# A change to a kernel

A Trainium2 kernel in Tile for eight cores. Each change is traced through the code before it is run; then its result is given, and at the end why.

## The inputs

From the reference program:

~~~python
kernel_name = 'mk_decoder_preln_d1_seqx_r8_0d26a7'
~~~

The reference program's inputs, by name, type and shape, before any split over the cores:

~~~text
x: bfloat16 [4, 256, 256]
ctx_1024: bfloat16 [4, 256, 128]
L0_attn_q_w: bfloat16 [256, 256]
L0_attn_q_b: bfloat16 [256]
L0_attn_k_w: bfloat16 [256, 256]
L0_attn_k_b: bfloat16 [256]
L0_attn_v_w: bfloat16 [256, 256]
L0_attn_v_b: bfloat16 [256]
L0_attn_o_w: bfloat16 [256, 256]
L0_attn_o_b: bfloat16 [256]
L0_xattn_Wq: bfloat16 [128, 128]
L0_xattn_bq: bfloat16 [128]
L0_xattn_Wk: bfloat16 [128, 128]
L0_xattn_bk: bfloat16 [128]
L0_ffn_W1: bfloat16 [1024, 256]
L0_ffn_W2: bfloat16 [256, 1024]
L0_ffn_W3: bfloat16 [1024, 256]
~~~

## The kernel

This version passes the check below.

~~~python
import ml_dtypes
import numpy as np
import concourse.bass as bass
from concourse import mybir
BF = mybir.dt.bfloat16
F32 = mybir.dt.float32
ALU = mybir.AluOpType
ACT = mybir.ActivationFunctionType
AX = mybir.AxisListType
ENG = mybir.EngineType
CORES = ("core_a", "core_b", "hbm")
def input_shard_spec():
    return {
        "x": (("core_a", "core_b"), None, None),
        "ctx_1024": (("core_a", "core_b"), None, None),
        "L0_ffn_W1": (CORES, None),
        "L0_ffn_W3": (CORES, None),
        "L0_ffn_W2": (CORES, None),
    }
def _hadamard(n):
    h = np.ones((1, 1), np.float32)
    while h.shape[0] < n:
        h = np.block([[h, h], [h, -h]])
    return h
def _signs():
    h8 = _hadamard(8)
    s = np.zeros((32, 4, 2, 8, 32), np.float32)
    for d in range(32):
        for jj in range(4):
            for jl in range(2):
                s[d, jj, jl, :, d] = h8[:, 2 * jj + jl]
    return s.reshape(128, 512)
def kernel(tc, ins, outs):
    nc = tc.nc
    out = outs[0]
    bf = ml_dtypes.bfloat16
    c1_np = np.concatenate([np.eye(128), np.kron(np.eye(8), np.ones((16, 16)))], axis=1).astype(bf)
    c2_np = np.concatenate([_hadamard(128) / 32.0, _signs()], axis=1).astype(bf)
    c3_np = np.zeros((128, 2, 257), np.float32)
    for m in range(2):
        c3_np[:, m, m * 128 : (m + 1) * 128] = np.eye(128)
    c3_np[:, :, 0:256] -= 1.0 / 256
    c3_np[:, :, 256] = 1.0 / 256
    c1_dram = nc.inline_tensor(c1_np, name="c1")
    c2_dram = nc.inline_tensor(c2_np, name="c2")
    c3_dram = nc.inline_tensor(c3_np.astype(bf), name="c3")
    V, S, T, G = nc.vector, nc.scalar, nc.tensor, nc.gpsimd
    def row(ap):
        return ap.rearrange("(a d) -> a d", a=1)
    with (
        tc.sbuf_pool(name="sb", bufs=1) as sb,
        tc.psum_pool(name="pm", bufs=4) as p_m,
        tc.psum_pool(name="pw", bufs=2) as p_w,
        tc.psum_pool(name="pe", bufs=1) as p_e,
        tc.psum_pool(name="pf", bufs=1) as p_f,
        tc.manual_schedule(engines={ENG.PE, ENG.Activation, ENG.DVE, ENG.Pool}),
    ):
        def ps(pool, shape, dtype=F32):
            return pool.tile(shape, dtype, name="bank", tag="bank")
        def tile(name, shape, dtype=BF):
            return sb.tile(shape, dtype, name=name)
        w13a = tile("w13a", [128, 8, 2, 2, 128])
        w2a = tile("w2a", [128, 8, 256])
        every = tile("every", [128, 8, 256])
        xb = tile("xb", [128, 2, 256])
        wkT = tile("wkT", [128, 2, 256])
        wvT = tile("wvT", [128, 2, 256])
        wqT = tile("wqT", [128, 2, 256])
        won = tile("won", [128, 2, 256])
        wqn = tile("wqn", [128, 2, 256])
        c1 = tile("c1s", [128, 256])
        c2 = tile("c2s", [128, 640])
        cx = tile("cx", [128, 2, 128])
        wxq = tile("wxq", [128, 128])
        wxk = tile("wxk", [128, 128])
        cI = tile("cI", [128, 2, 257])
        w13s = tile("w13s", [128, 2, 2, 128])
        w2n = tile("w2n", [128, 256])
        SP = nc.sync
        half = T.snap(T.partition_id() % 2)
        SP.dma_start(out=xb[:], in_=ins["x"][0].rearrange("(h p) d -> p h d", p=128))
        S.dma_start(out=c1[:], in_=c1_dram[:, :])
        SP.dma_start(out=cx[:], in_=ins["ctx_1024"][0].rearrange("(h p) c -> p h c", p=128))
        SP.dma_start_transpose(out=wkT[:], in_=ins["L0_attn_k_w"][:, :])
        SP.dma_start_transpose(out=wvT[:], in_=ins["L0_attn_v_w"][:, :])
        SP.dma_start_transpose(out=w13s[:, 0], in_=ins["L0_ffn_W1"][:, :])
        SP.dma_start_transpose(out=w13s[:, 1], in_=ins["L0_ffn_W3"][:, :])
        ident, mask = c1[:, 0:128], c1[:, 128:256]
        had, sgn = c2[:, 0:128], c2[:, 128:640].rearrange("p (l f) -> p l f", l=2)
        S.preload_act_table_set("natural_log_exp_and_others")
        S.dma_start(out=wqn[:], in_=ins["L0_attn_q_w"].rearrange("(c p) i -> p c i", p=128))
        dum = tile("dum", [128, 256])
        kb = tile("kb", [128, 256])
        vb = tile("vb", [128, 256])
        qb = tile("qb", [128, 256])
        ob = tile("ob", [128, 256])
        obcol = tile("obcol", [128, 2])
        nmean = tile("nmean", [128, 257])
        bq = tile("bq", [128, 1])
        ones2 = tile("ones2", [128, 128])
        vext = tile("vext", [128, 2, 2, 129])
        for z in (dum, kb, vb, qb, ob):
            V.memset(z[:], 0.0)
            if z is kb or z is qb:
                V.memset(z[0:2, :], 1.0)
        V.memset(ones2[:], 0.0)
        V.memset(ones2[0:2, :], 1.0)
        V.memset(nmean[:, 0:256], -1.0 / 256)
        V.memset(nmean[:, 256:257], 1.0 / 256)
        V.memset(vext[:, :, :, 128:129], 1.0)
        G.dma_start(out=wxq[:], in_=ins["L0_xattn_Wq"][:, :])
        G.dma_start(out=wxk[:], in_=ins["L0_xattn_Wk"][:, :])
        G.dma_start(out=bq[:], in_=ins["L0_xattn_bq"].rearrange("(d a) -> d a", a=1))
        G.dma_start(out=kb[0:1, :], in_=row(ins["L0_attn_k_b"]))
        G.dma_start(out=vb[0:1, :], in_=row(ins["L0_attn_v_b"]))
        G.dma_start(out=qb[0:1, :], in_=row(ins["L0_attn_q_b"]))
        G.dma_start(out=cI[:], in_=c3_dram[:, :, :])
        G.dma_start(out=won[:], in_=ins["L0_attn_o_w"].rearrange("(c p) i -> p c i", p=128))
        G.dma_start(out=obcol[:], in_=ins["L0_attn_o_b"].rearrange("(j d) -> d j", d=128))
        G.dma_start(out=ob[0:1, :], in_=row(ins["L0_attn_o_b"]))
        G.dma_start(out=w2n[:], in_=ins["L0_ffn_W2"].rearrange("d (j f) -> (d j) f", j=4))
        G.dma_start(out=c2[:], in_=c2_dram[:, :])
        pdum = ps(p_f, [128, 256])
        def warm(n):
            for _ in range(n):
                T.matmul(pdum[:], dum[:, 0:128], dum[:], start=True, stop=True)
        warm(10)
        st = tile("st", [128, 2, 6], F32)
        mv = tile("mv", [128, 2, 2], F32)
        rs = tile("rs", [128, 2], F32)
        xn = tile("xn", [128, 2, 256])
        xc = tile("xc", [128, 2, 257])
        xnT = tile("xnT", [128, 2, 2, 128])
        ctxT = tile("ctxT", [128, 256])
        mm_ = tile("mm", [128, 128])
        u_ = tile("u", [128, 1], F32)
        rT = tile("rT", [128, 256])
        woTc = tile("woTc", [128, 2, 257])
        kp = tile("kp", [128, 2, 256])
        ek = tile("ek", [128, 2, 256], F32)
        qp = tile("qp", [128, 2, 128])
        eq = tile("eq", [128, 2, 128], F32)
        ksum = tile("ksum", [128, 2], F32)
        mx = tile("mx", [128, 2], F32)
        sm = tile("sm", [128, 2], F32)
        pr = tile("pr", [128, 2, 256])
        dgs = tile("dgs", [128, 2, 257])
        aT = tile("aT", [128, 2, 257])
        def rstd1(h):
            S.activation(out=rs[:, h : h + 1], in_=mv[:, h, 1:2], func=ACT.Ln, bias=1e-5)
            S.activation(out=rs[:, h : h + 1], in_=rs[:, h : h + 1], func=ACT.Exp, scale=-0.5)
        def norm(h):
            V.tensor_scalar(
                out=xn[:, h, :], in0=xb[:, h, :], scalar1=mv[:, h, 0:1], scalar2=rs[:, h : h + 1],
                op0=ALU.subtract, op1=ALU.mult,
            )
        def center(h):
            V.tensor_scalar(out=xc[:, h, 0:256], in0=xb[:, h, :], scalar1=mv[:, h, 0:1], scalar2=None, op0=ALU.subtract)
        def t_x(h):
            p_ = ps(p_m, [128, 2, 128], BF)
            for c in range(2):
                T.transpose(p_[:, c, :], xn[:, h, c * 128 : (c + 1) * 128], ident)
            V.tensor_copy(out=xnT[:, h], in_=p_[:])
        for h in range(2):
            V.bn_stats(out=st[:, h, :], in_=xb[:, h, :])
            V.bn_aggr(out=mv[:, h, :], in_=st[:, h, :])
            rstd1(h)
        pcx = ps(p_w, [128, 256], BF)
        for h in range(2):
            T.transpose(pcx[:, h * 128 : (h + 1) * 128], cx[:, h, :], ident)
        pM = ps(p_e, [128, 129])
        T.matmul(pM[:, 0:128], wxq[:], wxk[:], start=True, stop=True)
        S.copy(out=ctxT[:], in_=pcx[:])
        S.copy(out=mm_[:], in_=pM[:, 0:128])
        pwq = ps(p_w, [128, 2, 256], BF)
        for c in range(2):
            for j in range(2):
                T.transpose(pwq[:, c, j * 128 : (j + 1) * 128], wqn[:, j, c * 128 : (c + 1) * 128], ident)
        S.copy(out=wqT[:], in_=pwq[:])
        norm(0)
        center(0)
        norm(1)
        t_x(0)
        center(1)
        t_x(1)
        V.tensor_copy(out=xc[:, :, 256], in_=mv[:, :, 0])
        def proj(p_, h, w, bias):
            for c in range(2):
                T.matmul(p_[:], xnT[:, h, c, :], w[:, c, :], start=(c == 0), stop=False)
            T.matmul(p_[:], ones2[:], bias[:], start=False, stop=True)
        def elu_relu(e, p):
            S.activation(out=e, in_=p, func=ACT.Relu, scale=-1.0, bias=1.0)
        def elu_exp(e):
            S.activation(out=e, in_=e, func=ACT.Exp, scale=-1.0)
        def elu_max(o, e, p):
            V.tensor_tensor(out=o, in0=e, in1=p, op=ALU.max)
        def v_out(h):
            S.copy(out=vext[:, h, :, 0:128], in_=pv[h][:].rearrange("p (c e) -> p c e", c=2))
        pk_ = [ps(p_m, [128, 256]) for _ in range(2)]
        pv = [ps(p_m, [128, 256]) for _ in range(2)]
        proj(pk_[0], 0, wkT, kb)
        proj(pk_[1], 1, wkT, kb)
        T.matmul(pM[:, 128:129], wxk[:], bq[:], start=True, stop=True)
        V.tensor_copy(out=u_[:], in_=pM[:, 128:129])
        pR = ps(p_w, [128, 256])
        T.matmul(pR[:], mm_[:], ctxT[:], start=True, stop=True)
        elu_relu(ek[:, 0, :], pk_[0][:])
        elu_exp(ek[:, 0, :])
        V.tensor_scalar(out=ek[:, 1, :], in0=pk_[1][:], scalar1=1.0, scalar2=None, op0=ALU.min)
        V.tensor_scalar(out=rT[:], in0=pR[:], scalar1=u_[:], scalar2=None, op0=ALU.add)
        proj(pv[0], 0, wvT, vb)
        proj(pv[1], 1, wvT, vb)
        pen = ps(p_e, [128, 2, 256])
        pq = ps(p_f, [128, 2, 128])
        xnTf = xnT[:].rearrange("p h c t -> p (h c t)")
        for j in range(2):
            T.matmul(pq[:, j, :], qb[:, j * 128 : (j + 1) * 128], ones2[:], start=True, stop=False)
            for c in range(2):
                T.matmul(
                    pq[:, j, :], wqT[:, c, j * 128 : (j + 1) * 128], xnTf[:, bass.ds(half * 256 + c * 128, 128)],
                    start=False, stop=(c == 1),
                )
        for m in range(2):
            T.matmul(pen[:, m, :], rT[:, m * 128 : (m + 1) * 128], ctxT[:], start=True, stop=True)
        S.activation(out=ek[:, 1, :], in_=ek[:, 1, :], func=ACT.Exp, bias=-1.0)
        v_out(0)
        v_out(1)
        elu_max(kp[:, 0, :], ek[:, 0, :], pk_[0][:])
        elu_max(kp[:, 1, :], ek[:, 1, :], pk_[1][:])
        elu_relu(eq[:], pq[:])
        elu_exp(eq[:])
        def rowmax(m):
            V.tensor_reduce(out=mx[:, m : m + 1], in_=pen[:, m, :], axis=AX.X, op=ALU.max, negate=True)
        def softmax_exp(m):
            S.activation(out=pr[:, m, :], in_=pen[:, m, :], func=ACT.Exp, bias=mx[:, m : m + 1], accum_out=sm[:, m : m + 1])
        cc_ctx = tc.collective(
            replica_groups=[list(range(8))], shared_outs=[w13a[:], w2a[:], every[:]], sems=6
        )
        cc = cc_ctx.__enter__()
        inc13 = cc.remote_dma_broadcast_einops(
            w13a[:].rearrange("p r w c h -> p r (w c h)"), w13s[:].rearrange("p w c h -> p (w c h)"),
            remote_sem=cc.sems[0], repeat="R p f -> S p R f",
        )
        kvbd = tile("kvbd", [128, 2, 128])
        kz = tile("kz", [128, 2, 128])
        an = tile("an", [128, 2, 128])
        rz = tile("rz", [128, 2, 128], F32)
        w2u = tile("w2u", [128, 256])
        w2s = tile("w2s", [128, 256])
        pk = ps(p_m, [128, 2, 129])
        for c in range(2):
            for h in range(2):
                T.matmul(pk[:, c, :], kp[:, h, c * 128 : (c + 1) * 128], vext[:, h, c, :], start=(h == 0), stop=(h == 1))
        rowmax(0)
        V.tensor_copy(out=ksum[:], in_=pk[:, :, 128])
        for c in range(2):
            S.activation(out=kz[:, c, :], in_=mask, func=ACT.Copy, scale=ksum[:, c : c + 1])
        rowmax(1)
        softmax_exp(0)
        elu_max(qp[:], eq[:], pq[:])
        V.tensor_tensor(out=kvbd[:], in0=pk[:, :, 0:128], in1=mask.unsqueeze(1).to_broadcast([128, 2, 128]), op=ALU.mult)
        pwo = [ps(p_w, [128, 257]) for _ in range(2)]
        for c in range(2):
            for j in range(2):
                T.matmul(pwo[c][:], won[:, j, c * 128 : (c + 1) * 128], cI[:, j, :], start=(j == 0), stop=(j == 1))
        xcf = xc[:].rearrange("p h d -> p (h d)")
        p1 = ps(p_m, [128, 257])
        for c in range(2):
            T.matmul(p1[:], obcol[:, c : c + 1].to_broadcast([128, 128]), nmean[:], start=(c == 0), stop=False)
        T.matmul(p1[:], ident, xcf[:, bass.ds(half * 257, 257)], start=False, stop=False)
        T.matmul(p1[:, 0:256], ones2[:], ob[:], start=False, stop=False)
        pz = ps(p_m, [128, 2, 128])
        for c in range(2):
            T.matmul(pz[:, c, :], kz[:, c, :], qp[:, c, :], start=True, stop=True)
        for c in range(2):
            S.activation(out=rz[:, c, :], in_=pz[:, c, :], func=ACT.Ln, bias=1e-6)
        for c in range(2):
            S.activation(out=rz[:, c, :], in_=rz[:, c, :], func=ACT.Exp, scale=-1.0)
        softmax_exp(1)
        for c in range(2):
            V.tensor_copy(out=woTc[:, c, :], in_=pwo[c][:])
        pa = ps(p_m, [128, 2, 128])
        for c in range(2):
            T.matmul(pa[:, c, :], kvbd[:, c, :], qp[:, c, :], start=True, stop=True)
        p1T = ps(p_m, [128, 2, 128])
        for j in range(2):
            T.matmul(p1T[:, j, :], xcf[:, bass.ds(half * 257 + j * 128, 128)], ident, start=(j == 0), stop=False)
            T.matmul(p1T[:, j, :], ob[:, j * 128 : (j + 1) * 128], ones2[:], start=False, stop=False)
            for c in range(2):
                T.matmul(p1T[:, j, :], nmean[:, 0:128], obcol[:, c : c + 1].to_broadcast([128, 128]), start=False, stop=False)
        for c in range(2):
            V.tensor_tensor(out=an[:, c, :], in0=pa[:, c, :], in1=rz[:, c, :], op=ALU.mult)
        V.reciprocal(out=sm[:], in_=sm[:])
        for m in range(2):
            V.tensor_scalar(out=dgs[:, m, :], in0=cI[:, m, :], scalar1=sm[:, m : m + 1], scalar2=None, op0=ALU.mult)
        for c in range(2):
            T.matmul(p1[:], an[:, c, :], woTc[:, c, :], start=False, stop=(c == 1))
        for c in range(2):
            for j in range(2):
                T.matmul(p1T[:, j, :], woTc[:, c, j * 128 : (j + 1) * 128], an[:, c, :], start=False, stop=(j == 1 and c == 1))
        pat = []
        for n in range(2):
            pat.append(ps((p_e, p_w)[n], [128, 257]))
            for m in range(2):
                T.matmul(pat[n][:], pr[:, m, n * 128 : (n + 1) * 128], dgs[:, m, :], start=(m == 0), stop=(m == 1))
        pu = ps(p_w, [128, 256])
        for l in range(2):
            T.matmul(pu[:], w2n[:, l * 128 : (l + 1) * 128], sgn[:, l, :], start=(l == 0), stop=(l == 1))
        x1T = tile("x1T", [128, 2, 128])
        x1 = tile("x1", [128, 257], F32)
        st2 = tile("st2", [128, 6], F32)
        mv2 = tile("mv2", [128, 2], F32)
        rs2 = tile("rs2", [128, 1], F32)
        m2 = tile("m2", [128, 1], F32)
        S.copy(out=x1T[:], in_=p1T[:])
        S.copy(out=aT[:, 0, :], in_=pat[0][:])
        V.bn_stats(out=st2[:], in_=p1[:, 0:256])
        V.tensor_copy(out=aT[:, 1, :], in_=pat[1][:])
        V.bn_aggr(out=mv2[:], in_=st2[:])
        S.activation(out=rs2[:], in_=mv2[:, 1:2], func=ACT.Ln, bias=1e-5)
        S.activation(out=rs2[:], in_=rs2[:], func=ACT.Exp, scale=-0.5)
        V.tensor_copy(out=x1[:], in_=p1[:])
        S.copy(out=w2u[:], in_=pu[:])
        py = ps(p_m, [128, 257])
        for c in range(2):
            T.matmul(py[:], x1T[:, c, :], aT[:, c, :], start=(c == 0), stop=(c == 1))
        pv2 = ps(p_w, [128, 256])
        T.matmul(pv2[:], had, w2u[:], start=True, stop=True)
        S.copy(out=w2s[:], in_=pv2[:])
        inc2 = cc.remote_dma_broadcast_einops(w2a[:], w2s[:], remote_sem=cc.sems[1], repeat="R p f -> S p R f")
        x2 = tile("x2", [128, 256])
        x2r = tile("x2r", [128, 256], F32)
        V.scalar_tensor_tensor(out=x2[:], in0=py[:, 0:256], scalar=rs2[:], in1=x1[:, 0:256], op0=ALU.mult, op1=ALU.add)
        st3 = tile("st3", [128, 6], F32)
        mv3 = tile("mv3", [128, 2], F32)
        rs3 = tile("rs3", [128, 1], F32)
        rs3b = tile("rs3b", [128, 1])
        x2T = tile("x2T", [128, 2, 128])
        x3T = tile("x3T", [128, 2, 128])
        p3 = ps(p_e, [128, 2, 128], BF)
        for c in range(2):
            T.transpose(p3[:, c, :], x2[:, c * 128 : (c + 1) * 128], ident)
        S.copy(out=x2T[:], in_=p3[:])
        V.bn_stats(out=st3[:], in_=x2[:])
        V.bn_aggr(out=mv3[:], in_=st3[:])
        S.activation(out=rs3[:], in_=mv3[:, 1:2], func=ACT.Ln, bias=1e-5)
        S.activation(out=rs3b[:], in_=rs3[:], func=ACT.Exp, scale=-0.5)
        S.preload_act_table_set("silu_and_others")
        V.scalar_tensor_tensor(out=m2[:], in0=py[:, 256:257], scalar=rs2[:], in1=x1[:, 256:257], op0=ALU.mult, op1=ALU.add)
        V.tensor_scalar(out=x2r[:], in0=x2[:], scalar1=m2[:], scalar2=None, op0=ALU.add)
        cc.wait_inc(cc.sems[0], inc13, acquire=[w13a[:]])
        cc.wait_inc(cc.sems[1], inc2, acquire=[w2a[:]])
        gs = tile("gs", [128, 8, 128])
        hT = tile("hT", [128, 8, 128])
        def up(dst, w, j, src):
            for c in range(2):
                T.matmul(dst, w13a[:, j, w, c, :], src[:, c, :], start=(c == 0), stop=(c == 1))
        pl = [ps(p_w, [128, 4, 128]) for _ in range(2)]
        for j in range(3):
            up(pl[j // 4][:, j % 4, :], 1, j, x2T)
        prs = ps(p_e, [128, 128])
        T.matmul(prs[:], rs3b[:].to_broadcast([128, 128]), ident, start=True, stop=True)
        V.tensor_tensor(out=x3T[:], in0=x2T[:], in1=prs[:].unsqueeze(1).to_broadcast([128, 2, 128]), op=ALU.mult)
        V.tensor_copy(out=rs3[:], in_=rs3b[:])
        for j in range(3, 8):
            up(pl[j // 4][:, j % 4, :], 1, j, x2T)
        ls = tile("ls", [128, 6, 128])
        V.tensor_copy(out=ls[:, 0:4, :], in_=pl[0][:])
        V.tensor_copy(out=ls[:, 4:6, :], in_=pl[1][:, 0:2, :])
        pf = ps(p_f, [128, 256])
        def down(j):
            T.matmul(
                pf[:].rearrange("p (r d) -> p r d", r=8), hT[:, j, :], w2a[:, :, j * 32 : (j + 1) * 32],
                start=(j == 0), stop=(j == 7),
            )
        for b, n in ((0, 2), (2, 2), (4, 2), (6, 1), (7, 1)):
            pg = ps(p_m if b < 7 else p_e, [128, n, 128])
            for i in range(n):
                up(pg[:, i, :], 0, b + i, x3T)
            S.activation(out=gs[:, b : b + n, :], in_=pg[:], func=ACT.Silu)
            V.tensor_tensor(
                out=hT[:, b : b + n, :], in0=ls[:, b : b + n, :] if b < 6 else pl[1][:, b - 4 : b - 4 + n, :],
                in1=gs[:, b : b + n, :], op=ALU.mult,
            )
        for j in range(8):
            down(j)
        xf = tile("xf", [128, 256])
        V.scalar_tensor_tensor(out=xf[:], in0=pf[:], scalar=rs3[:], in1=x2r[:], op0=ALU.mult, op1=ALU.add)
        pieces = [slice(0, 16), slice(16, 48), slice(48, 96), slice(96, 128)]
        incs = [
            cc.remote_dma_broadcast_einops(every[p], xf[p], remote_sem=cc.sems[2 + k], repeat="R p f -> S p R f")
            for k, p in enumerate(pieces)
        ]
        for k, p in enumerate(pieces):
            cc.wait_inc(cc.sems[2 + k], incs[k], acquire=[every[p]])
        cc_ctx.__exit__(None, None, None)
        for k, p in enumerate(pieces):
            SP.dma_start(out=out.rearrange("b (h p) d -> p (b h) d", p=128)[p], in_=every[p])
~~~

## The check

Each version is built for the chip and then run in the instruction-level simulator with its race detector on. The run must end, and the outputs must be finite and agree with the reference within bounds. A version can fail by a data race, a semaphore race, a deadlock, NaN or inf, wrong values, a read of memory that it has not written, or a refusal by the build. The simulator fills memory that was never written with NaN and refuses most reads of bytes that still belong to an earlier tile. Tile gives a tile its slot at its first write; tiles of one tag take their slots in the order in which the code first writes them, while other ready work may be reordered; a deadlock over slots is found when the kernel is built. The race detector takes semaphore waits and drains, with what follows from them, as order. Queue order serves between TensorE's matmuls and transposes, except in the row-tile case below; on another engine it does not order a compute instruction's write after an earlier compute instruction's read, whatever the distance. It also counts as data races, when nothing orders them, two engines on one PSUM bank and 32-partition quadrant, reads included; two matmuls from different row tiles of one tiling mode into one bank and quadrant; and two Pool instructions in which different Q7 cores both read or both write the same 16 partitions, the cores being counted from each operand's start partition. A wait on an engine's compute instruction covers its earlier compute instructions. Most reads of SBUF or PSUM bytes last written under another tensor's name are refused, padding included.

## Change 1, to the kernel above

~~~diff
--- before.py
+++ after.py
@@ -160,6 +160,8 @@
             p_ = ps(p_m, [128, 2, 128], BF)
             for c in range(2):
                 T.transpose(p_[:, c, :], xn[:, h, c * 128 : (c + 1) * 128], ident)
+            return p_
+        def t_out(h, p_):
             V.tensor_copy(out=xnT[:, h], in_=p_[:])
         for h in range(2):
             V.bn_stats(out=st[:, h, :], in_=xb[:, h, :])
@@ -172,17 +174,18 @@
         T.matmul(pM[:, 0:128], wxq[:], wxk[:], start=True, stop=True)
         S.copy(out=ctxT[:], in_=pcx[:])
         S.copy(out=mm_[:], in_=pM[:, 0:128])
+        norm(0)
+        center(0)
+        norm(1)
+        ptx0 = t_x(0)
         pwq = ps(p_w, [128, 2, 256], BF)
         for c in range(2):
             for j in range(2):
                 T.transpose(pwq[:, c, j * 128 : (j + 1) * 128], wqn[:, j, c * 128 : (c + 1) * 128], ident)
         S.copy(out=wqT[:], in_=pwq[:])
-        norm(0)
-        center(0)
-        norm(1)
-        t_x(0)
+        t_out(0, ptx0)
         center(1)
-        t_x(1)
+        t_out(1, t_x(1))
         V.tensor_copy(out=xc[:, :, 256], in_=mv[:, :, 0])
         def proj(p_, h, w, bias):
             for c in range(2):
@@ -247,22 +250,24 @@
         rz = tile("rz", [128, 2, 128], F32)
         w2u = tile("w2u", [128, 256])
         w2s = tile("w2s", [128, 256])
+        pwo = [ps(p_w, [128, 257]) for _ in range(2)]
+        for c in range(2):
+            for j in range(2):
+                T.matmul(pwo[c][:], won[:, j, c * 128 : (c + 1) * 128], cI[:, j, :], start=(j == 0), stop=(j == 1))
         pk = ps(p_m, [128, 2, 129])
         for c in range(2):
             for h in range(2):
                 T.matmul(pk[:, c, :], kp[:, h, c * 128 : (c + 1) * 128], vext[:, h, c, :], start=(h == 0), stop=(h == 1))
         rowmax(0)
-        V.tensor_copy(out=ksum[:], in_=pk[:, :, 128])
-        for c in range(2):
-            S.activation(out=kz[:, c, :], in_=mask, func=ACT.Copy, scale=ksum[:, c : c + 1])
         rowmax(1)
+        for c in range(2):
+            V.tensor_scalar(out=kz[:, c, :], in0=mask, scalar1=pk[:, c, 128:129], scalar2=None, op0=ALU.mult)
+        S.copy(out=woTc[:, 0, :], in_=pwo[0][:])
         softmax_exp(0)
+        softmax_exp(1)
         elu_max(qp[:], eq[:], pq[:])
         V.tensor_tensor(out=kvbd[:], in0=pk[:, :, 0:128], in1=mask.unsqueeze(1).to_broadcast([128, 2, 128]), op=ALU.mult)
-        pwo = [ps(p_w, [128, 257]) for _ in range(2)]
-        for c in range(2):
-            for j in range(2):
-                T.matmul(pwo[c][:], won[:, j, c * 128 : (c + 1) * 128], cI[:, j, :], start=(j == 0), stop=(j == 1))
+        V.tensor_copy(out=woTc[:, 1, :], in_=pwo[1][:])
         xcf = xc[:].rearrange("p h d -> p (h d)")
         p1 = ps(p_m, [128, 257])
         for c in range(2):
@@ -276,9 +281,6 @@
             S.activation(out=rz[:, c, :], in_=pz[:, c, :], func=ACT.Ln, bias=1e-6)
         for c in range(2):
             S.activation(out=rz[:, c, :], in_=rz[:, c, :], func=ACT.Exp, scale=-1.0)
-        softmax_exp(1)
-        for c in range(2):
-            V.tensor_copy(out=woTc[:, c, :], in_=pwo[c][:])
         pa = ps(p_m, [128, 2, 128])
         for c in range(2):
             T.matmul(pa[:, c, :], kvbd[:, c, :], qp[:, c, :], start=True, stop=True)
@@ -288,21 +290,21 @@
             T.matmul(p1T[:, j, :], ob[:, j * 128 : (j + 1) * 128], ones2[:], start=False, stop=False)
             for c in range(2):
                 T.matmul(p1T[:, j, :], nmean[:, 0:128], obcol[:, c : c + 1].to_broadcast([128, 128]), start=False, stop=False)
-        for c in range(2):
-            V.tensor_tensor(out=an[:, c, :], in0=pa[:, c, :], in1=rz[:, c, :], op=ALU.mult)
         V.reciprocal(out=sm[:], in_=sm[:])
         for m in range(2):
             V.tensor_scalar(out=dgs[:, m, :], in0=cI[:, m, :], scalar1=sm[:, m : m + 1], scalar2=None, op0=ALU.mult)
         for c in range(2):
-            T.matmul(p1[:], an[:, c, :], woTc[:, c, :], start=False, stop=(c == 1))
-        for c in range(2):
-            for j in range(2):
-                T.matmul(p1T[:, j, :], woTc[:, c, j * 128 : (j + 1) * 128], an[:, c, :], start=False, stop=(j == 1 and c == 1))
+            V.tensor_tensor(out=an[:, c, :], in0=pa[:, c, :], in1=rz[:, c, :], op=ALU.mult)
         pat = []
         for n in range(2):
             pat.append(ps((p_e, p_w)[n], [128, 257]))
             for m in range(2):
                 T.matmul(pat[n][:], pr[:, m, n * 128 : (n + 1) * 128], dgs[:, m, :], start=(m == 0), stop=(m == 1))
+        for c in range(2):
+            T.matmul(p1[:], an[:, c, :], woTc[:, c, :], start=False, stop=(c == 1))
+        for c in range(2):
+            for j in range(2):
+                T.matmul(p1T[:, j, :], woTc[:, c, j * 128 : (j + 1) * 128], an[:, c, :], start=False, stop=(j == 1 and c == 1))
         pu = ps(p_w, [128, 256])
         for l in range(2):
             T.matmul(pu[:], w2n[:, l * 128 : (l + 1) * 128], sgn[:, l, :], start=(l == 0), stop=(l == 1))
@@ -312,10 +314,10 @@
         mv2 = tile("mv2", [128, 2], F32)
         rs2 = tile("rs2", [128, 1], F32)
         m2 = tile("m2", [128, 1], F32)
+        for n in range(2):
+            S.copy(out=aT[:, n, :], in_=pat[n][:])
+        V.bn_stats(out=st2[:], in_=p1[:, 0:256])
         S.copy(out=x1T[:], in_=p1T[:])
-        S.copy(out=aT[:, 0, :], in_=pat[0][:])
-        V.bn_stats(out=st2[:], in_=p1[:, 0:256])
-        V.tensor_copy(out=aT[:, 1, :], in_=pat[1][:])
         V.bn_aggr(out=mv2[:], in_=st2[:])
         S.activation(out=rs2[:], in_=mv2[:, 1:2], func=ACT.Ln, bias=1e-5)
         S.activation(out=rs2[:], in_=rs2[:], func=ACT.Exp, scale=-0.5)
@@ -331,6 +333,7 @@
         x2 = tile("x2", [128, 256])
         x2r = tile("x2r", [128, 256], F32)
         V.scalar_tensor_tensor(out=x2[:], in0=py[:, 0:256], scalar=rs2[:], in1=x1[:, 0:256], op0=ALU.mult, op1=ALU.add)
+        V.scalar_tensor_tensor(out=m2[:], in0=py[:, 256:257], scalar=rs2[:], in1=x1[:, 256:257], op0=ALU.mult, op1=ALU.add)
         st3 = tile("st3", [128, 6], F32)
         mv3 = tile("mv3", [128, 2], F32)
         rs3 = tile("rs3", [128, 1], F32)
@@ -340,14 +343,13 @@
         p3 = ps(p_e, [128, 2, 128], BF)
         for c in range(2):
             T.transpose(p3[:, c, :], x2[:, c * 128 : (c + 1) * 128], ident)
+        S.activation(out=x2r[:], in_=x2[:], func=ACT.Identity, bias=m2[:])
         S.copy(out=x2T[:], in_=p3[:])
         V.bn_stats(out=st3[:], in_=x2[:])
         V.bn_aggr(out=mv3[:], in_=st3[:])
         S.activation(out=rs3[:], in_=mv3[:, 1:2], func=ACT.Ln, bias=1e-5)
         S.activation(out=rs3b[:], in_=rs3[:], func=ACT.Exp, scale=-0.5)
         S.preload_act_table_set("silu_and_others")
-        V.scalar_tensor_tensor(out=m2[:], in0=py[:, 256:257], scalar=rs2[:], in1=x1[:, 256:257], op0=ALU.mult, op1=ALU.add)
-        V.tensor_scalar(out=x2r[:], in0=x2[:], scalar1=m2[:], scalar2=None, op0=ALU.add)
         cc.wait_inc(cc.sems[0], inc13, acquire=[w13a[:]])
         cc.wait_inc(cc.sems[1], inc2, acquire=[w2a[:]])
         gs = tile("gs", [128, 8, 128])
@@ -361,7 +363,6 @@
         prs = ps(p_e, [128, 128])
         T.matmul(prs[:], rs3b[:].to_broadcast([128, 128]), ident, start=True, stop=True)
         V.tensor_tensor(out=x3T[:], in0=x2T[:], in1=prs[:].unsqueeze(1).to_broadcast([128, 2, 128]), op=ALU.mult)
-        V.tensor_copy(out=rs3[:], in_=rs3b[:])
         for j in range(3, 8):
             up(pl[j // 4][:, j % 4, :], 1, j, x2T)
         ls = tile("ls", [128, 6, 128])
@@ -385,7 +386,7 @@
         for j in range(8):
             down(j)
         xf = tile("xf", [128, 256])
-        V.scalar_tensor_tensor(out=xf[:], in0=pf[:], scalar=rs3[:], in1=x2r[:], op0=ALU.mult, op1=ALU.add)
+        V.scalar_tensor_tensor(out=xf[:], in0=pf[:], scalar=rs3b[:], in1=x2r[:], op0=ALU.mult, op1=ALU.add)
         pieces = [slice(0, 16), slice(16, 48), slice(48, 96), slice(96, 128)]
         incs = [
             cc.remote_dma_broadcast_einops(every[p], xf[p], remote_sem=cc.sems[2 + k], repeat="R p f -> S p R f")
~~~

### Trace

1. Hunks in order.
 - t_x splits into t_x (PE transposes, returns the p_m bank) and t_out (DVE copy into xnT).
 - norm(0), center(0), norm(1) and `ptx0 = t_x(0)` move ahead of pwq (p_w).
 - pwo (two p_w banks) moves ahead of pk. The ksum copy is removed. kz moves from ACT to DVE, with its scalar read from PSUM bank pk. woTc[:, 0] goes to ACT, and softmax_exp(1) moves up.
 - The later softmax_exp(1) and woTc copies go away.
 - The an multiplies move after dgs, and the pat matmuls move before the closing p1 and p1T matmuls.
 - Both aT copies go to ACT, ahead of x1T.
 - m2 moves up. x2r moves to ACT as Identity with bias m2.
 - The copy rs3 <- rs3b is removed, and xf takes rs3b (bf16) as its scalar.

2. Does the split t_x leave an unwritten or lost bank? `ptx0 = t_x(0)` writes both halves of ptx0, and `t_out(0, ptx0)` reads them. In `t_out(1, t_x(1))` the argument is evaluated first, so the transposes precede the copy. norm(0) and norm(1) precede the transposes that read xn. xnT is complete before proj. mv and rs come from the bn_stats and rstd1 loop above.

3. Slots of p_w (2), in order of first write: pcx, pwq, pR, pwo0, pwo1, pat[1], pu, pv2, pl0, pl1.
 - pR needs pcx: its last reader `S.copy(out=ctxT[:]...` is earlier.
 - pwo0 needs pwq: `S.copy(out=wqT[:]...` is earlier.
 - pwo1 needs pR: the rT tensor_scalar is earlier.
 - pat[1] needs pwo0: `S.copy(out=woTc[:, 0, :], in_=pwo[0][:])` now stands before it.
 - pu needs pwo1: `V.tensor_copy(out=woTc[:, 1, :], in_=pwo[1][:])` stands before it.
 - pv2 needs pat[1]: the n=1 trip of the aT copy loop is earlier.
 - pl0 follows the w2u copy, and pl1 follows the w2s copy.
 Every release is earlier in the code than the write that needs it.

4. Slots of p_m (4): ptx0, ptx1, pk_0, pk_1, pv0, pv1, pk, p1, pz, pa, p1T, py, then pg four times. pv0 and pv1 take the ptx banks after t_out. pk and p1 follow the two elu_max(kp) reads. pz and pa follow v_out(0) and v_out(1). p1T needs pk: its last reads are the two kz instructions and kvbd, all above p1T. py follows the reads of pz, pa, p1T or p1, all of which are earlier. The order survives.

5. Slots of p_e (1): pM, pen, pat[0], p3, prs, pg. pat[0] needs pen free, and pen's last reader softmax_exp(1) is now higher up. p3 follows the aT[:, 0] copy, and prs follows the x2T copy. p_f (1): pdum, pq, pf; pq's last read is elu_max(qp), before pf.

6. Could the engine queues cross? The four compute engines are under manual_schedule, so they keep the code's order. Take ACT: copy woTc[:, 0] waits on pwo0 (PE, earlier). softmax_exp(0) and (1) wait on the two rowmax reductions (DVE, earlier). Ln on rz waits on pz, which needs kz and qp from DVE. DVE runs rowmax 0, rowmax 1, kz 0, kz 1, qp, kvbd, woTc[:, 1]. kz waits on pk, and pk waits on kp and vext, all above. qp waits on eq from ACT, issued earlier. Each wait points backward in the code, so no cycle can form.

7. Is `scalar1=pk[:, c, 128:129]` legal? VectorE can read PSUM. The PSUM page of the Trainium skill limits a VectorE instruction to one tensor input in PSUM and says pointer scalars do not count. Here the tensor input is mask in SBUF, so the PSUM operand is only the scalar. It is fp32 at element offset 128 or 257 of the bank, so it is 4-byte aligned. pk[:, c, 128] is the product with the ones column of vext, written by `V.memset(vext[:, :, :, 128:129], 1.0)`. Both groups, c=0 and c=1, have closed by then. The c=1 start clears only bits, not the data of c=0, and no later matmul accumulates on c=0. kz therefore equals mask times the same fp32 sum, in bf16 as before.

8. Does a bank see two engines at once? pk is now read by DVE alone. pwo0 is read by ACT and pwo1 by DVE, in separate banks. pen is read by DVE (rowmax) and then by ACT. The exps need mx, and Tile also serialises two engines on one bank of a tensor. pat[0] and pat[1] are read by ACT alone, p1 by DVE alone, and p1T by ACT alone.

9. Are sm and dgs still ready? softmax_exp(0) writes sm[:, 0:1] and softmax_exp(1) writes sm[:, 1:2]. Both precede `V.reciprocal(out=sm[:], in_=sm[:])`, then dgs, then pat, which also reads pr. Each activation names its own accum_out column and its own bias mx column.

10. Does moving pat break the open groups in p1 and p1T? p1 was started by the obcol matmul at c=0; p1T was started at j=0 only. The starts in pat fall on the pat[0] bank (p_e) and the pat[1] bank (p_w), never on the p_m banks holding p1 and p1T, so their bits stay set. an is written from pa and rz before the closing matmuls. Both woTc halves are written, including column 256, which the p1 matmul reads and cI supplies.

11. The tail of that hunk: x1T is read from p1T after its stop at j=1, c=1. bn_stats reads columns 0 to 255 of p1. py needs x1T and aT, both copied before it. A late ACT copy is slower at most.

12. m2 and x2r: m2 reads py[:, 256:257], rs2 and x1[:, 256:257], all written before. `S.activation(out=x2r[:], in_=x2[:], func=ACT.Identity, bias=m2[:])` computes x2 + m2 in fp32, as the old add did. m2 is an fp32 [128, 1] pointer. The ScalarE page says identity is filler in every table set, and the line stands before the silu preload. xf's read of x2r on DVE is a tracked dependency on ACT.

13. Is `scalar=rs3b[:]`, a bf16 pointer, acceptable? The VectorE page allows any 1-, 2- or 4-byte dtype and names a bf16 scale. It is the only pointer scalar in the instruction. The removed copy merely widened rs3b to fp32, so the value is identical. rs3b is written by the Exp line, and nothing overwrites it.

14. Leftovers: ksum is still named by tile() but never written or read, so it takes no slot. rs3 is still written by Ln and read by Exp. No semaphore, inc or wait_inc line changed, and w2s is still written before its broadcast.

15. Weighing: no fault was found on a printed line. The riskiest new accesses are the PSUM pointer scalar in kz and the bf16 scalar in xf, where a builder check not shown could object. The VectorE and PSUM rules cover both, and `V.tensor_scalar(out=kz[:, c, :], in0=mask, ...)` keeps its tensor input in SBUF. The tight slot, pwo0 to pat[1], is closed by the early woTc[:, 0] copy. The forecast is a pass.

Verdict before the run: it passes the check (chance of passing: 85 in 100).

### Result

The version passed the check.

## Why change 1 passed

A near version read memory that it had not written, or went out of bounds:

~~~text
concourse.bass_interp.WorkerFailure: Worker process crashed during simulation: 1 (exit code 1), 2 (exit code 1), 3 (exit code 1), 4 (exit code 1), 5 (exit code 1), 6 (exit code 1), 7 (exit code 1), 8 (exit code 1)
Worker 1 raised RuntimeError: Attempt to read data for sbuf tensor m2_360 (id: 64) accessed memory that's uninitialized
(The other workers' errors are in this exception's `raised`, and on stderr.)
~~~

From that version to this one:

~~~diff
--- before.py
+++ after.py
@@ -334,4 +334,5 @@
         x2r = tile("x2r", [128, 256], F32)
         V.scalar_tensor_tensor(out=x2[:], in0=py[:, 0:256], scalar=rs2[:], in1=x1[:, 0:256], op0=ALU.mult, op1=ALU.add)
+        V.scalar_tensor_tensor(out=m2[:], in0=py[:, 256:257], scalar=rs2[:], in1=x1[:, 256:257], op0=ALU.mult, op1=ALU.add)
         st3 = tile("st3", [128, 6], F32)
         mv3 = tile("mv3", [128, 2], F32)
@@ -345,5 +346,4 @@
         S.activation(out=x2r[:], in_=x2[:], func=ACT.Identity, bias=m2[:])
         S.copy(out=x2T[:], in_=p3[:])
-        V.scalar_tensor_tensor(out=m2[:], in0=py[:, 256:257], scalar=rs2[:], in1=x1[:, 256:257], op0=ALU.mult, op1=ALU.add)
         V.bn_stats(out=st3[:], in_=x2[:])
         V.bn_aggr(out=mv3[:], in_=st3[:])
~~~

The place most easily broken is `S.activation(out=x2r[:], in_=x2[:], func=ACT.Identity, bias=m2[:])`. The change moves the add from the line after m2's writer on DVE to a ScalarE line just before `S.copy(out=x2T[:], in_=p3[:])`. `tile("m2", [128, 1], F32)` only names the buffer; its sole writer is `V.scalar_tensor_tensor(out=m2[:], in0=py[:, 256:257], ...)`.

Tile derives dependencies from the accesses in the order the code makes them, so that writer must stand above the read. The version puts it directly after x2's writer, whose inputs `py`, `rs2` and `x1` it shares, and so ScalarE waits for it.

The near version left the writer below the x2T copy. The ScalarE read was then traced with no earlier write to wait for, and the run stopped with "sbuf tensor m2_360 ... accessed memory that's uninitialized". Moving that one line is the whole difference between the two versions. The deciding rule, that a read needs an earlier write of its bytes, comes from the check and the message.

The moved add is otherwise sound: the ScalarE page allows a per-partition pointer bias and lists identity in every table set. The slot orders of p_w, p_m and p_e also hold, with `S.copy(out=woTc[:, 0, :], in_=pwo[0][:])` ahead of pat[1].

On a chip. No chip run of this version is shown, and a pass in the simulator leaves that open.

The trace in hindsight. The forecast was right. Step 12 touches the deciding place but argues it thinly: it lists what m2's writer reads, "all written before", and the pointer's type, yet never says outright that m2's write stands above x2r's read. Only "m2 moves up" in step 1 implies it. Step 15 ranks the kz and xf scalars as riskiest; the near version's message points at m2 instead. The pass settles step 15's doubt whether the builder would object to the PSUM scalar in kz or the bf16 scalar in xf. Step 6 rests on `tc.manual_schedule` keeping each listed engine's code order, which the printed lines name but do not show at work.

To carry over. When a consumer moves to another engine and earlier in the code, find the writer of every operand, pointer bias included, and check that it still stands above the new read, because Tile orders a read only after writes that the code makes before it.
